# Second PSUM home for the scores of batch 1, new homes for the warm-up matmuls and for one down-projection tile, and a reordered start, routing and expert-tile hand-over

A Trainium2 kernel in raw Bass, reviewed for correctness before it was run.

## The reference

~~~python
import numpy as np
import jax
import jax.numpy as jnp
def _softmax(x, axis=-1):
    return jax.nn.softmax(x, axis=axis)
def _gelu(x):
    return jax.nn.gelu(x, approximate=True)
def _silu(x):
    return jax.nn.silu(x)
def _sigmoid(x):
    return jax.nn.sigmoid(x)
def _layernorm(x, axis=-1, eps=1e-05):
    m = jnp.mean(x, axis=axis, keepdims=True)
    v = jnp.var(x, axis=axis, keepdims=True)
    return (x - m) / jnp.sqrt(v + eps)
def _scatter_add(tgt, idx, src, axis=0):
    return tgt.at[idx].add(src)
def _segment_sum(src, seg, n):
    return jax.ops.segment_sum(src, seg, n)
kernel_name = 'mk_flamingo_gated_d1_seqx_r8_f60df6'
def setup_inputs(seed: int=0):
    np.random.seed(seed)
    _w = jnp.asarray
    def _rec_inputs():
        import jax
        import jax.numpy as jnp
        _rk = jax.random.key(seed)
        x = -0.0003929 + 0.9999 * jax.random.normal(jax.random.fold_in(_rk, 1), (16, 100, 128), jnp.float32)
        _lenS = 100 - jax.random.randint(jax.random.fold_in(_rk, 7), (16,), 0, max(1, 100 // 4) + 1, jnp.int32)
        _lenS2 = 1444 - jax.random.randint(jax.random.fold_in(_rk, 8), (16,), 0, max(1, 1444 // 4) + 1, jnp.int32)
        _ctx_1024P = jax.random.normal(jax.random.fold_in(_rk, 11), (16, 16, 128), jnp.float32)
        _ctx_1024c = jax.random.dirichlet(jax.random.fold_in(_rk, 511), 0.3 * jnp.ones((16,), jnp.float32), (16, 1444))
        _ctx_1024t = jnp.einsum('bsk,bkd->bsd', _ctx_1024c, _ctx_1024P)
        _ctx_1024t = _ctx_1024t * jax.lax.rsqrt(jnp.mean(jnp.square(_ctx_1024t)) + 1e-12) * 0.953939
        ctx_1024 = 2.81802e-05 + 1.00001 * (_ctx_1024t + 0.3 * jax.random.normal(jax.random.fold_in(_rk, 611), (16, 1444, 128), jnp.float32))
        _validS = jnp.arange(100)[None, :] < _lenS[:, None]
        _validS2 = jnp.arange(1444)[None, :] < _lenS2[:, None]
        _causal = jnp.tril(jnp.ones((100, 100), dtype=bool))
        mask_BxS2_fk0 = jnp.where(jnp.broadcast_to(_validS2[:, :], (16, 1444)), 0.0, 1.0).astype(jnp.float32)
        _g = jax.random.normal(jax.random.fold_in(_rk, 9001), (2, 1), jnp.float32)
        _g = jnp.sign(_g) * jnp.maximum(jnp.abs(_g), 1.0) + (_g == 0) * 1.0
        g_xattn = _g[0]
        g_ffn = _g[1]
        return (x, ctx_1024, mask_BxS2_fk0, g_xattn, g_ffn)
    x, ctx_1024, mask_BxS2_fk0, g_xattn, g_ffn = _rec_inputs()
    def _L0_xattn_setup():
        import jax, jax.numpy as jnp
        import numpy as np
        B, LQ, LK, D = (8, 256, 256, 128)
        key = jax.random.key(seed)
        k1, k2, k3, k4, k5 = jax.random.split(key, 5)
        inp = jax.random.normal(k1, (B, LQ, D), dtype=jnp.float32)
        memory = jax.random.normal(k2, (B, LK, D), dtype=jnp.float32)
        mask = (jax.random.uniform(k3, (B, LK)) < 0.15).astype(jnp.float32)
        w_input = jax.random.uniform(k4, (1, D), dtype=jnp.float32, minval=-1.0 / np.sqrt(D), maxval=1.0 / np.sqrt(D))
        dot_scale = jax.random.uniform(k5, (D,), dtype=jnp.float32, minval=0.0, maxval=1.0 / np.sqrt(D))
        return {'input': inp, 'memory': memory, 'mask': mask, 'w_input': w_input, 'dot_scale': dot_scale}
    _L0_xattn_all = _L0_xattn_setup()
    _L0_xattn_in = {k: v for k, v in _L0_xattn_all.items() if k in ('w_input', 'dot_scale')}
    del _L0_xattn_all
    def _L0_ffn_setup():
        import jax, jax.numpy as jnp
        import numpy as np
        B, S, D, F, E, TOPK = (4, 256, 128, 512, 8, 2)
        def _moe_forward(x, W_router, W_gate, W_up, W_down):
            logits = jnp.einsum('bsd,ed->bse', x, W_router)
            probs = jax.nn.softmax(logits, axis=-1)
            gates, indices = jax.lax.top_k(probs, TOPK)
            gates = gates / jnp.sum(gates, axis=-1, keepdims=True)
            weights = jnp.sum(gates[..., None] * jax.nn.one_hot(indices, E, dtype=x.dtype), axis=-2)
            weights_e = jnp.moveaxis(weights, -1, 0)
            def body(acc, params):
                wg, wu, wd, wt = params
                gate = jax.nn.silu(jnp.einsum('bsd,fd->bsf', x, wg))
                up = jnp.einsum('bsd,fd->bsf', x, wu)
                y = jnp.einsum('bsf,df->bsd', gate * up, wd)
                return (acc + wt[..., None] * y, None)
            out, _ = jax.lax.scan(body, jnp.zeros_like(x), (W_gate, W_up, W_down, weights_e))
            return out
        key = jax.random.key(seed)
        k1, k2, k3, k4, k5 = jax.random.split(key, 5)
        x = jax.random.normal(k1, (B, S, D), dtype=jnp.float32)
        W_router = jax.random.normal(k2, (E, D), dtype=jnp.float32) / np.sqrt(D)
        W_gate = jax.random.normal(k3, (E, F, D), dtype=jnp.float32) / np.sqrt(D)
        W_up = jax.random.normal(k4, (E, F, D), dtype=jnp.float32) / np.sqrt(D)
        W_down = jax.random.normal(k5, (E, D, F), dtype=jnp.float32) / np.sqrt(F)
        return {'x': x, 'W_router': W_router, 'W_gate': W_gate, 'W_up': W_up, 'W_down': W_down}
    _L0_ffn_all = _L0_ffn_setup()
    _L0_ffn_in = {k: v for k, v in _L0_ffn_all.items() if k in ('W_router', 'W_gate', 'W_up', 'W_down')}
    del _L0_ffn_all
    return {'x': x, 'ctx_1024': ctx_1024, 'mask_BxS2_fk0': mask_BxS2_fk0, 'g_xattn': g_xattn, 'g_ffn': g_ffn, 'L0_xattn_w_input': _L0_xattn_in['w_input'], 'L0_xattn_dot_scale': _L0_xattn_in['dot_scale'], 'L0_ffn_W_router': _L0_ffn_in['W_router'], 'L0_ffn_W_gate': _L0_ffn_in['W_gate'], 'L0_ffn_W_up': _L0_ffn_in['W_up'], 'L0_ffn_W_down': _L0_ffn_in['W_down']}
def reference(x, ctx_1024, mask_BxS2_fk0, g_xattn, g_ffn, L0_xattn_w_input, L0_xattn_dot_scale, L0_ffn_W_router, L0_ffn_W_gate, L0_ffn_W_up, L0_ffn_W_down):
    import jax
    import jax.numpy as jnp
    def _L0_xattn_ref(input, memory, mask, w_input, dot_scale):
        import jax, jax.numpy as jnp
        import numpy as np
        B, LQ, LK, D = (8, 256, 256, 128)
        input_dot = jnp.einsum('bqd,od->bqo', input, w_input)
        cross_dot = jnp.einsum('bqd,bkd->bqk', input * dot_scale, memory)
        att = input_dot + cross_dot - 1e+30 * mask[:, None, :]
        weight_one = jax.nn.softmax(att, axis=-1)
        output_one = jnp.einsum('bqk,bkd->bqd', weight_one, memory)
        return output_one
    def _L0_ffn_ref(x, W_router, W_gate, W_up, W_down):
        import jax, jax.numpy as jnp
        import numpy as np
        B, S, D, F, E, TOPK = (4, 256, 128, 512, 8, 2)
        def _moe_forward(x, W_router, W_gate, W_up, W_down):
            logits = jnp.einsum('bsd,ed->bse', x, W_router)
            probs = jax.nn.softmax(logits, axis=-1)
            gates, indices = jax.lax.top_k(probs, TOPK)
            gates = gates / jnp.sum(gates, axis=-1, keepdims=True)
            weights = jnp.sum(gates[..., None] * jax.nn.one_hot(indices, E, dtype=x.dtype), axis=-2)
            weights_e = jnp.moveaxis(weights, -1, 0)
            def body(acc, params):
                wg, wu, wd, wt = params
                gate = jax.nn.silu(jnp.einsum('bsd,fd->bsf', x, wg))
                up = jnp.einsum('bsd,fd->bsf', x, wu)
                y = jnp.einsum('bsf,df->bsd', gate * up, wd)
                return (acc + wt[..., None] * y, None)
            out, _ = jax.lax.scan(body, jnp.zeros_like(x), (W_gate, W_up, W_down, weights_e))
            return out
        return _moe_forward(x, W_router, W_gate, W_up, W_down)
    x = x + jnp.tanh(g_xattn[0]) * _L0_xattn_ref(_layernorm(x, axis=-1), ctx_1024, mask_BxS2_fk0, L0_xattn_w_input, L0_xattn_dot_scale)
    x = x + jnp.tanh(g_ffn[0]) * _L0_ffn_ref(_layernorm(x, axis=-1), L0_ffn_W_router, L0_ffn_W_gate, L0_ffn_W_up, L0_ffn_W_down)
    return x
_drawn_inputs = setup_inputs
def setup_inputs(seed=0):
    import zlib
    import numpy as np
    out = dict(_drawn_inputs(seed))
    spreads = {}
    factors = {}
    for name, (base, spread) in spreads.items():
        noise = np.random.default_rng([zlib.crc32(name.encode()), seed]).standard_normal(out[name].shape)
        drawn = base * np.exp(spread * noise) if base else spread * noise
        out[name] = jnp.asarray(drawn.astype(out[name].dtype))
    for name, factor in factors.items():
        out[name] = (out[name] * factor).astype(out[name].dtype)
    return out
~~~

## The kernel before

This version passed the check below.

Parts that the change does not touch are left out, as marked.

~~~python
from contextlib import ExitStack
import concourse.bass as bass
from concourse import mybir
ALU = mybir.AluOpType
ACT = mybir.ActivationFunctionType
F32 = mybir.dt.float32
F32R = mybir.dt.float32r
I32 = mybir.dt.int32
U32 = mybir.dt.uint32
X = mybir.AxisListType.X
P = 128
CHUNKS = 12
GROUPS = 3
GROUP = CHUNKS // GROUPS
RING = 4
CTX_RING = 3
W_RING = 3
COL_RING = 3
YRING = 8
NEG = -1e30
LOWEST = -3.0e38
EPS = 1e-5
EULER = 2.718281828459045
# ... lines 24 to 27 left out
PARTS = [(b, b + 2) for b in range(0, 16, 2)]
EARLY_PART = 4
EARLY = 8
REGION = 1792
ROUNDED = {4: (0,), 5: (1,), 6: (2, 3), 7: (4,), 8: (5, 6), 9: (7,), 10: (8, 9), 11: (10,), 12: (11, 12), 13: (13,),
           14: (14, 15)}
TAIL_ROWS = 384
def build(nc, x, ctx, ctx_cols, mask, w_input, w_small, w_experts, out):
    Q, B, D = x.shape
    K = ctx.shape[1]
    E = w_small.shape[1] - 3
    W = w_experts.shape[1]
    F = W // 3 // E
    FC = F // P
    UP, DOWN = E * F, 2 * E * F
    WC, DC = DOWN // B, E * F // B
    rows, starts = key_order(K)
    BODY = P * (CHUNKS - 1)
    TAIL = K - BODY
# ... lines 47 to 49 left out
    TOKENS = B * Q
    LAST = len(PARTS) - 1
    SURE = PARTS[EARLY_PART][1] * Q
    T = (2 * TOKENS + E * (P - 1)) // P
    ROW = D + 2
    DUMMY = E * REGION
    LATE = T - EARLY
    LOOP, LOOP_END = 3 * RING, T - RING
    assert REGION >= TOKENS + P and REGION >= (TOKENS + P - 1) // P * P
    assert EARLY * P <= 2 * SURE - E * (P - 1) + P - 1 and PARTS[-1][1] == B
    CUTS = 4
    MAIN = Q // 16 * 16
    WIDE = (Q + 15) // 16 * 16
    PIECES = 3
    PIECE = mask.shape[1] // PIECES
    LOW = 64
    assert PIECE == 512 and K <= PIECES * PIECE and B * PIECES <= LOW
    SPREAD = TAIL_ROWS // P
    assert TAIL_ROWS >= (TOKENS - PARTS[-2][1] * Q) + P - 1 and PARTS[-2][1] * Q + TAIL_ROWS <= REGION
    CUT = B // CUTS
    QUARTER = E * F // 4
    assert [c for b in sorted(ROUNDED) for c in ROUNDED[b]] == list(range(B))
    assert (LOOP_END - LOOP) % YRING == 0 and T % YRING == 0 and EARLY < LOOP and EARLY <= YRING
    slots = nc.dram_tensor("slots", [DUMMY + P, ROW], F32).ap()
    results = nc.dram_tensor("results", [2 * TOKENS + YRING * P, D], F32).ap()
    with ExitStack() as stack:
        def sb(name, shape, dt=F32):
            return stack.enter_context(nc.sbuf_tensor(name, shape, dt))
        def sem(name):
            return stack.enter_context(nc.semaphore(name))
        psum = stack.enter_context(nc.psum_tensor("psum", [P, 8, 512], F32))
        scores_ps = psum[:, 0:3, :].rearrange("p a n -> p (a n)")
        ring_ps = [psum[:, 3 + g, :] for g in range(GROUPS)]
        router_ps = psum[:, 6, :]
        attn_ps = psum[:, 7, :]
        rank_ps = psum[:, 2, 424:512]
        last_rank_ps = psum[:, 6, 2 * P:512]
        gate_ps = [psum[:, 0, :], psum[:, 2, :]]
        up_ps = [psum[:, 1, :], psum[:, 3, :]]
        hidT_ps = psum[:, 4, :]
        rowT_ps = psum[:, 5, 0:P]
        y_ps = psum[:, 7, 0:D]
        identity = sb("identity", [P, P])
        x_all = sb("x_all", [Q, B, D])
        zeros = sb("zeros", [Q, K])
        small = sb("small", [P, 3 + E])
        ds_col, gates_in, wr_sb = small[:, 0:1], small[:, 1:3], small[:, 3:3 + E]
        wi_rows = sb("wi_rows", [Q, D])
        weighed = sb("weighed", [Q, D])
        input_dot = sb("input_dot", [Q, 2])
        above = sb("above", [Q, 2])
        tanh_g = sb("tanh_g", [P, 2])
        w_raw = sb("w_raw", [P, W_RING, WC])
        w_hi = sb("w_hi", [P, DOWN], F32R)
        w_lo = sb("w_lo", [P, DOWN], F32R)
        w_down = sb("w_down", [P, E * F])
        ctx_sb = sb("ctx_sb", [P, CTX_RING, CHUNKS, D])
        ctxT = sb("ctxT", [P, COL_RING, K])
        scores = sb("scores", [P, K])
        probs = sb("probs", [P, K])
        probsT = sb("probsT", [P, CHUNKS, Q])
# ... lines 111 to 132 left out
        N = 2
        G = 2
# ... lines 135 to 195 left out
        X_GROUPS = [(0, 2), (2, 4), (4, 8), (8, 12), (12, 16)]
# ... lines 197 to 283 left out
        out_stored = sem("out_stored")
        def wait(eng, semaphore, value):
            if not isinstance(value, int) or value > 0:
                eng.wait_ge(semaphore, value)
        def apart(eng):
            eng.nop(nofuse=True)
        def over_tiles(eng, step, after=None):
            for n in range(LOOP):
                step(0, n)
                if after:
                    after(n)
            with eng.Fori(0, (LOOP_END - LOOP) // YRING) as i:
                for k in range(LOOP, LOOP + YRING):
                    step(i, k)
            for n in range(LOOP_END, T + 2):
                step(0, n)
        def pairs(j, m):
            return results[j * TOKENS:(j + 1) * TOKENS, :].rearrange("(q b) d -> q b d", b=B)[0:MAIN, m * CUT:(m + 1) * CUT, :]
        def last_pairs(j):
            return results[j * TOKENS:(j + 1) * TOKENS, :].rearrange("(q b) d -> q b d", b=B)[MAIN:Q, :, :]
        block = stack.enter_context(nc.Block())
        @block.sync
        def _(sp):
            def load_x(g):
                b0, b1 = X_GROUPS[g]
                if g < 2:
                    sp.dma_start(x_all[:, b0:b1, :], x[:, b0:b1, :]).then_inc(x_loaded[g], 16)
                else:
                    sp.dma_start(x_all[0:MAIN, b0:b1, :], x[0:MAIN, b0:b1, :]).then_inc(x_loaded[g], 16)
                    sp.dma_start(x_all[MAIN:Q, b0:b1, :], x[MAIN:Q, b0:b1, :]).then_inc(x_loaded[g], 16)
            def load_ctx(b):
# ... lines 315 to 317 left out
                sp.dma_start(ctx_sb[0:TAIL, s, CHUNKS - 1, :], ctx[b, BODY:K, :]).then_inc(ctx_loaded[s], 16)
            def load_cols(b):
                sp.dma_start(ctxT[:, b % COL_RING, :], ctx_cols[b, :, 0:K]).then_inc(col_loaded[b % COL_RING], 16)
            def load_weights(b):
                wait(sp, w_lo_done, b - W_RING + 1)
                sp.dma_start(w_raw[:, b % W_RING, :], w_experts[:, b * WC:(b + 1) * WC]).then_inc(w_loaded[b % W_RING], 16)
            def load_down(m):
                at = m * QUARTER
                sp.dma_start(w_down[:, at:at + QUARTER], w_experts[:, DOWN + at:DOWN + at + QUARTER]).then_inc(down_loaded, 16)
            pieces = mask.rearrange("b (t n) -> (b t) n", n=PIECE)
            load_x(0)
            sp.dma_start(mask_raw[0:B * PIECES, :], pieces).then_inc(mask_loaded, 16)
            sp.dma_start(mask_raw[B * PIECES:LOW, :], pieces[0:LOW - B * PIECES, :]).then_inc(mask_loaded, 16)
            sp.dma_start(mask_raw[LOW:mask_rows, :], pieces).then_inc(mask_loaded, 16)
            load_cols(0)
            load_x(1)
            load_cols(1)
            load_ctx(0)
            load_x(2)
            load_cols(2)
            load_ctx(1)
            sp.wait_ge(scores_raw, 1)
            load_cols(COL_RING)
            load_ctx(2)
            load_x(3)
            for b in range(1, B - 2):
                if b + COL_RING < B:
                    sp.wait_ge(scores_raw, b + 1)
                    load_cols(b + COL_RING)
                sp.wait_ge(scores_done, b + 1)
                for c in ROUNDED.get(b + 1, ()):
                    load_weights(c)
# ... lines 350 to 358 left out
            def load_rows(i, k):
                n = i * YRING + k
                if k == EARLY:
                    sp.wait_ge(late_ready, 1)
                    sp.wait_ge(empty_stored, 16)
                    sp.wait_ge(scattered[1], 16 * 2 * (B - PARTS[EARLY_PART][1]))
                wait(sp, hidden_done, n - YRING + 1)
                at = sp.value_load(tile_row[0:1, bass.ds(n, 1)], min_val=0, max_val=DUMMY)
                sp.dma_start(row_in[:, k % YRING, :], slots[bass.ds(at, P), :]).then_inc(row_loaded[k % YRING], 16)
            def clear_tail(e):
                at = sp.value_load(tail_row[0:1, e:e + 1], min_val=0, max_val=DUMMY - TAIL_ROWS)
# ... lines 370 to 396 left out
        def _(pool):
# ... lines 398 to 402 left out
            def root1(b0, b1):
                pool.wait_ge(mv1_done, b1)
                apart(pool)
                nc.gpsimd.tensor_scalar(var1[:, b0:b1], mv1[:, b0:b1, 1], EPS, None, ALU.add).then_inc(var1_done, b1 - b0)
                nc.gpsimd.tensor_scalar(back1[:, b0:b1], mv1[:, b0:b1, 0], -1.0, 0.0, ALU.mult, ALU.add).then_inc(back1_done, b1 - b0)
                pool.wait_ge(var1_done, b1)
                nc.gpsimd.tensor_tensor(rstd1[:, b0:b1], var1[:, b0:b1], power[:, 0:b1 - b0], ALU.pow).then_inc(rstd1_done, b1 - b0)
            def root2(b):
                s = b % 2
                pool.wait_ge(mv2_done, b + 1)
                apart(pool)
                nc.gpsimd.tensor_scalar(var2[:, s:s + 1], mv2[:, s, 1:2], EPS, None, ALU.add).then_inc(var2_done, 1)
                nc.gpsimd.tensor_scalar(back2[:, s:s + 1], mv2[:, s, 0:1], -1.0, 0.0, ALU.mult, ALU.add).then_inc(back2_done, 1)
                pool.wait_ge(var2_done, b + 1)
# ... lines 417 to 443 left out
            def normalise1(b):
                s = b % 2
                pool.wait_ge(rstd1_done, b + 1)
                wait(pool, qT_raw, b - 1)
                wait(pool, input_dot_done, b - 1)
                pool.wait_ge(back1_done, b + 1)
                nc.gpsimd.tensor_scalar(xn[:, s, :], x_all[:, b, :], back1[:, b:b + 1], rstd1[:, b:b + 1],
# ... lines 451 to 462 left out
            def last_gates():
                b0, b1 = PARTS[LAST]
                n = b1 - b0
                pool.wait_ge(gap_done, LAST + 1)
                chain(nc.gpsimd.tensor_tensor(ratio[:, b0:b1], euler[:, 0:n], gap[:, b0:b1], ALU.pow))
                chain(nc.gpsimd.tensor_scalar(den[:, 0:n], ratio[:, b0:b1], 1.0, None, ALU.add))
# ... lines 469 to 473 left out
            sent = [0, 0]
            def scatter(b):
                late = b >= PARTS[EARLY_PART][1]
                pool.wait_ge(placed, b // N + 1)
                if b < PARTS[LAST][0]:
                    pool.wait_ge(gates_done, b // N + 1)
                for j in range(2):
                    sent[late] += 16
                    nc.gpsimd.indirect_dma_start(slots, bass.IndirectOffsetOnAxis(ap=slot_i[:, b, j:j + 1], axis=0),
                                                 pair_rows[:, b, j, :], None).then_inc(scattered[late], 16)
            def pair_landed(late):
                pool.wait_ge(scattered[late], sent[late])
            nc.gpsimd.memset(power[:, :], -0.5)
            link(nc.gpsimd.memset(identity[:, :], 0.0))
            nc.gpsimd.affine_select(out=identity[:, :], in_=identity[:, :], compare_op=ALU.not_equal, fill=1.0,
                                    base=0, pattern=[[-1, P]], channel_multiplier=1).then_inc(identity_done, 1)
            root1(0, 2)
            normalise1(0)
            normalise1(1)
            link(nc.gpsimd.memset(empty[:, :, :], 0.0))
            nc.gpsimd.memset(empty[:, :, D + 1:D + 2], float(4 * TOKENS)).then_inc(empty_done, 1)
            root1(2, 4)
            tables()
            for b in range(B):
                if b == B - 1:
                    pair_landed(0)
                    scatter(b - 5)
                if b >= 2:
                    root2(b - 2)
                    normalise2(b - 2)
                if 5 <= b < B - 1:
                    scatter(b - 5)
                if b == 2 or b == 6 or b == 10:
                    root1(b + 2, b + 6)
                if b + 2 < B:
                    normalise1(b + 2)
            scatter(11)
            root2(B - 2)
            normalise2(B - 2)
            pair_landed(1)
            scatter(12)
            root2(B - 1)
            normalise2(B - 1)
            pair_landed(1)
            scatter(13)
            last_gates()
            pool.wait_ge(tails_stored, 16 * E)
            pair_landed(1)
            scatter(14)
            pair_landed(1)
            scatter(15)
            pair_landed(1)
            def scatter_result(i, k):
                n = i * YRING + k
                s = k % YRING
                pool.wait_ge(y_done, n + 1)
                pool.wait_ge(dest_done, n + 1)
                if k % 2 == 0 and k < LOOP_END:
                    wait(pool, y_stored[(k - 1) % YRING], i * 16 + 16 * ((k + YRING - 1) // YRING) if k else 0)
                apart(pool)
                nc.gpsimd.indirect_dma_start(results, bass.IndirectOffsetOnAxis(ap=dest[:, s:s + 1], axis=0),
                                             y_sb[:, s, :], None).then_inc(y_stored[s], 16)
            for n in range(LOOP):
                scatter_result(0, n)
# ... lines 538 to 543 left out
        def _(act):
            act.dma_start(small[:, :], w_small).then_inc(small_loaded, 16)
            act.dma_start(wi_rows[:, :], w_input.rearrange("o d -> (o d)").partition_broadcast(Q)).then_inc(wi_loaded, 16)
            def copy_qT(b):
                act.wait_ge(qT_raw, b + 1)
                nc.scalar.activation(qT[:, b % 2, :], ring_ps[0][:, GROUP * Q:GROUP * Q + Q],
                                     ACT.Identity, scale=ds_col).then_inc(qT_done, 1)
            def copy_probsT(b, g):
                act.wait_ge(probsT_raw, b * GROUPS + g + 1)
                n = rows[g * GROUP]
                nc.scalar.activation(probsT[0:n, g * GROUP:(g + 1) * GROUP, :],
                                     ring_ps[g][0:n, 0:GROUP * Q].rearrange("p (c q) -> p c q", c=GROUP),
                                     ACT.Copy).then_inc(probsT_done, 1)
            def copy_xn2T(b):
                act.wait_ge(xn2T_raw, b + 1)
                nc.scalar.activation(xn2T[:, :], router_ps[:, 0:Q], ACT.Copy).then_inc(xn2T_done, 1)
            def round_weights(b):
                act.wait_ge(w_loaded[b % W_RING], 16 * (b // W_RING + 1))
                apart(act)
                nc.scalar.activation(w_hi[:, b * WC:(b + 1) * WC], w_raw[:, b % W_RING, :], ACT.Copy).then_inc(w_hi_done, 1)
            def exp_gap(p):
                b0, b1 = PARTS[p]
# ... lines 566 to 587 left out
            act.wait_ge(mask_loaded, 48)
            nc.scalar.activation(mask_split[:, :], mask_raw, ACT.Copy, scale=NEG).then_inc(mask_hi_done, 1)
            copy_qT(0)
            for b in range(B):
                step(b)
            def rowT_high(i, k, source=rowT_ps):
                n = i * YRING + k
                act.wait_ge(rowT_raw, n + 1)
                nc.scalar.activation(rowT_hi[:, k % 2, :], source, ACT.Copy).then_inc(rowT_hi_done, 1)
            def tile_step(i, k):
                n = i * YRING + k
                if 0 < k and k + 1 < T and k != EARLY - 1:
                    rowT_high(i, k + 1)
                if k == 2:
                    copy_xn2T(B - 1)
                if k < T:
                    act.wait_ge(gate_up_raw, n + 1)
                    wait(act, hidden_done, n - 1)
                    nc.scalar.activation(silu[k % 2], gate_ps[k % 2], ACT.Silu).then_inc(silu_done, 1)
                if k == 0:
                    copy_xn2T(B - 2)
                if 0 <= k - 1 < T:
                    act.wait_ge(hidT_raw, n)
                    wait(act, y_raw, n - 2)
                    nc.scalar.activation(hidT[:, (k - 1) % 2, :], hidT_ps, ACT.Copy).then_inc(hidT_done, 1)
                if k == EARLY - 1:
                    rowT_high(i, k + 1)
                if k - 2 >= 0:
                    s = (k - 2) % YRING
                    act.wait_ge(y_raw, n - 1)
                    wait(act, y_stored[s], i * 16 + 16 * ((k - 2) // YRING))
                    nc.scalar.activation(y_sb[:, s, :], y_ps, ACT.Copy).then_inc(y_done, 1)
            rowT_high(0, 0, first_rowT_ps)
            copy_xn2T(B - 3)
            for g in range(GROUPS):
                copy_probsT(B - 1, g)
            exp_gap(LAST - 1)
            nc.scalar.activation(warm[:, :], ds_col, ACT.Silu)
            rowT_high(0, 1)
            over_tiles(act, tile_step)
            act.wait_ge(attn_raw, B)
# ... lines 629 to 639 left out
        def _(dve):
            def statistics1(b):
                s = b % 2
                for g, (b0, b1) in enumerate(X_GROUPS):
                    if b == b0:
                        dve.wait_ge(x_loaded[g], 16 if g < 2 else 32)
                nc.vector.bn_stats(stats1[:, s, :], x_all[:, b, :]).then_inc(stats1_done, 1)
                dve.wait_ge(stats1_done, b + 1)
# ... lines 648 to 655 left out
            def attention_gain(b):
# ... lines 657 to 659 left out
                if b == 0:
                    dve.wait_ge(tanh_done, 1)
                nc.vector.tensor_scalar(gain[:, :], recip[:, :], tanh_g[0:Q, 0:1], None, ALU.mult).then_inc(gain_done, 1)
            def residual(b):
                dve.wait_ge(gain_done, b + 1)
                dve.wait_ge(attn_raw, b + 1)
                nc.vector.scalar_tensor_tensor(out=x_all[:, b, :], in0=attn_ps[0:Q, 0:D], scalar=gain[:, :],
                                               in1=x_all[:, b, :], op0=ALU.mult, op1=ALU.add).then_inc(x2_done, 1)
            def statistics2(b):
# ... lines 669 to 676 left out
                dve.wait_ge(w_hi_done, b + 1)
                apart(dve)
                nc.vector.tensor_tensor(w_lo[:, b * WC:(b + 1) * WC], w_raw[:, b % W_RING, :],
                                        w_hi[:, b * WC:(b + 1) * WC].bitcast(F32), ALU.subtract).then_inc(w_lo_done, 1)
            def masked_max(b):
                s = slice(b % 2, b % 2 + 1)
                dve.wait_ge(scores_raw, b + 1)
                wait(dve, probs_done, b)
                apart(dve)
                nc.vector.tensor_tensor_reduce(out=scores[0:Q, :], in0=scores_ps[0:Q, 0:K], in1=zeros[:, :],
                                               scale=1.0, scalar=LOWEST, op0=ALU.add, op1=ALU.max,
                                               accum_out=rowmax[:, s]).then_inc(scores_done, 1)
                dve.wait_ge(scores_done, b + 1)
                dve.wait_ge(input_dot_done, b + 1)
                nc.vector.tensor_scalar(above[:, s], rowmax[:, s], input_dot[:, s], None, ALU.add).then_inc(above_done, 1)
                dve.wait_ge(above_done, b + 1)
                nc.vector.tensor_tensor(negmax[:, s], input_dot[:, s], above[:, s], ALU.subtract).then_inc(negmax_done, 1)
            linked = [0]
            def link(ins):
# ... lines 696 to 706 left out
            def choose(p):
# ... lines 708 to 715 left out
                dve.wait_ge(passed_done, p + 1)
            def gate_pair(p):
                b0, b1 = PARTS[p]
                dve.wait_ge(ratio_done, p + 1)
                nc.vector.tensor_scalar(gate_den[:, :], ratio[:, b0:b1], 1.0, None, ALU.add).then_inc(gate_den_done, 1)
                dve.wait_ge(gate_den_done, p + 1)
                nc.vector.reciprocal(gate_up1[:, :], gate_den[:, :]).then_inc(gate_inverse_done, 1)
                dve.wait_ge(gate_inverse_done, p + 1)
                nc.vector.tensor_scalar(pair_rows[:, b0:b1, 0, D], gate_up1[:, :], tanh_g[0:Q, 1:2], None, ALU.mult).then_inc(gate_first_done, 1)
                dve.wait_ge(gate_first_done, p + 1)
                nc.vector.tensor_tensor(pair_rows[:, b0:b1, 1, D], pair_rows[:, b0:b1, 0, D], ratio[:, b0:b1], ALU.mult).then_inc(gates_done, 1)
            def ranks_of(p):
                return (last_rank_ps if p >= LAST - 1 else rank_ps)[0:Q, 0:(N + 1) * E].rearrange("q (b e) -> q b e", e=E)
            def place(p):
# ... lines 730 to 739 left out
                nc.vector.tensor_tensor(slot[:, :, :, :], choice[:, p % 2, :, :, :],
                                        at[:, 0:N, :].unsqueeze(2).to_broadcast([Q, N, 2, E]), ALU.mult).then_inc(rank_done, 1)
                dve.wait_ge(rank_done, p + 1)
                with nc.allow_low_precision(reason="row numbers are whole and written as integers"):
                    nc.vector.tensor_reduce(slot_i[:, b0:b1, :], slot[:, :, :, :], axis=X, op=ALU.add).then_inc(placed, 1)
# ... lines 745 to 764 left out
            def tile_rows(late):
# ... lines 766 to 774 left out
                nc.vector.tensor_scalar(tile_row[:, t0:t0 + nt], tile_at[:, 0:nt], float(DUMMY), None,
                                        ALU.min).then_inc(late_ready if late else early_ready, 1)
            def tile_experts(late):
                nt = LATE if late else EARLY
                t0 = EARLY if late else 0
                link(nc.vector.tensor_reduce(tile_sum[:, 0:nt], reached[:, 0:nt, :], axis=X, op=ALU.add))
                nc.vector.tensor_scalar(tile_expert[:, t0:t0 + nt], tile_sum[:, 0:nt], float(E - 1), None,
                                        ALU.min).then_inc(experts_ready, 1)
            def step(b):
                if b >= 2:
# ... lines 785 to 792 left out
                if b + 1 < B:
                    weigh_input(b + 1)
                if 4 <= b and b % 2 == 0:
                    place((b - 4) // 2)
                if b == 1:
                    for t in range(4, 8):
                        statistics1(t)
                if 3 <= b and b + 5 < B:
                    statistics1(b + 5)
                if 2 <= b < B - 1:
                    top_two(b - 2)
                if 3 <= b < B - 1 and b % 2 == 1:
                    choose((b - 3) // 2)
                if b == 12:
                    tile_counts(False)
                    tile_runs(False)
                if b == 14:
                    tile_rows(False)
                    tile_experts(False)
                if 4 <= b and b % 2 == 0:
                    gate_pair((b - 4) // 2)
                for c in split[1:]:
                    split_weights(c)
            nc.vector.memset(zeros[:, :], 0.0)
            dve.wait_ge(identity_done, 1)
            nc.vector.tensor_tensor(select[:, :], identity[0:mask_rows, 0:B * PIECES], identity[0:mask_rows, LOW:mask_rows],
                                    ALU.add).then_inc(select_done, 1)
            statistics1(0)
            statistics1(1)
            dve.wait_ge(mask_hi_done, 1)
            apart(dve)
            nc.vector.scalar_tensor_tensor(out=mask_split[LOW:mask_rows, :], in0=mask_raw[LOW:mask_rows, :], scalar=NEG,
                                           in1=mask_split[LOW:mask_rows, :].bitcast(F32), op0=ALU.mult,
                                           op1=ALU.subtract).then_inc(mask_lo_done, 1)
            dve.wait_ge(wi_loaded, 16)
# ... lines 828 to 837 left out
            def tile_step(i, k):
# ... lines 839 to 841 left out
                if k < T:
                    o = k % YRING
                    wait(dve, y_stored[o], i * 16 + 16 * (k // YRING))
                    nc.vector.tensor_tensor(dest[:, o:o + 1], row_in[:, o, D + 1:D + 2], spare[:, o:o + 1], ALU.min).then_inc(dest_done, 1)
                if k == 1:
# ... lines 847 to 852 left out
                if k < T:
                    dve.wait_ge(silu_done, n + 1)
                    wait(dve, hidT_raw, n - 1)
                    nc.vector.scalar_tensor_tensor(out=hidden[k % 2], in0=silu[k % 2], scalar=row_in[:, o, D:D + 1],
                                                   in1=up_ps[k % 2], op0=ALU.mult, op1=ALU.mult).then_inc(hidden_done, 1)
# ... lines 858 to 888 left out
            top_two(B - 3)
            choose(LAST - 1)
            place(LAST - 1)
            gate_pair(LAST - 1)
            rowT_low(0, 1)
            over_tiles(dve, tile_step, between)
            dve.wait_ge(xn2_done, B)
            for m in range(CUTS):
                add_first(m)
            for m in range(CUTS):
                add_second(m)
        @block.tensor
        def _(pe):
            pe.wait_ge(identity_done, 1)
            def keep_warm(n):
                for _ in range(n):
                    nc.tensor.matmul(ring_ps[GROUPS - 1][:, (GROUP - 1) * Q:GROUP * Q], identity[:, :], identity[:, 0:Q], start=True, stop=True)
            def transpose_q(b):
                pe.wait_ge(xn_done, b + 1)
                nc.tensor.transpose(ring_ps[0][:, GROUP * Q:GROUP * Q + Q], xn[:, b % 2, :],
                                    identity[0:Q, 0:Q]).then_inc(qT_raw, 1)
            def add_mask(b):
                pe.wait_ge(select_done, 1)
                pe.wait_ge(mask_lo_done, 1)
                wait(pe, scores_done, b)
                wait(pe, rank_done, (b - 3) // 2)
                for t, n in enumerate(range(0, K, PIECE)):
                    m = min(PIECE, K - n)
                    nc.tensor.matmul(scores_ps[0:Q, n:n + m], select[:, b * PIECES + t:b * PIECES + t + 1].to_broadcast([mask_rows, Q]), mask_split[:, 0:m], start=True, stop=False)
            def score(b):
                if b > 0:
                    add_mask(b)
                pe.wait_ge(qT_done, b + 1)
                pe.wait_ge(col_loaded[b % COL_RING], 16 * (b // COL_RING + 1))
                wait(pe, scores_done, b)
                wait(pe, rank_done, (b - 3) // 2)
                for n in range(0, K, 512):
                    m = min(512, K - n)
                    last = nc.tensor.matmul(scores_ps[0:Q, n:n + m], qT[:, b % 2, :], ctxT[:, b % COL_RING, n:n + m],
                                            start=False, stop=True)
                last.then_inc(scores_raw, 1)
            def transpose_probs(b):
                pe.wait_ge(probs_done, b + 1)
                for g in range(GROUPS):
                    for c in range(g * GROUP, (g + 1) * GROUP):
                        at = (c - g * GROUP) * Q
                        last = nc.tensor.transpose(ring_ps[g][0:rows[c], at:at + Q],
                                                   probs[0:Q, starts[c]:starts[c] + rows[c]], identity[0:Q, 0:Q])
                    last.then_inc(probsT_raw, 1)
            def attend(b, first_group, last_group):
                wait(pe, x2_done, b)
                pe.wait_ge(ctx_loaded[b % CTX_RING], 32 * (b // CTX_RING + 1))
                for g in range(first_group, last_group):
                    pe.wait_ge(probsT_done, b * GROUPS + g + 1)
                    for c in range(g * GROUP, (g + 1) * GROUP):
                        last = nc.tensor.matmul(attn_ps[0:Q, 0:D], probsT[0:rows[c], c, :], ctx_sb[0:rows[c], b % CTX_RING, c, :],
                                                start=(c == 0), stop=(c == CHUNKS - 1))
                if last_group == GROUPS:
                    last.then_inc(attn_raw, 1)
            def transpose_xn2(b):
                wait(pe, logits_done, b)
                pe.wait_ge(xn2_done, b + 1)
                nc.tensor.transpose(router_ps[:, 0:Q], pair_rows[:, b, 0, 0:D], identity[0:Q, 0:Q]).then_inc(xn2T_raw, 1)
            def route(b):
                if b == 0:
                    pe.wait_ge(small_loaded, 16)
                pe.wait_ge(xn2T_done, b + 1)
                nc.tensor.matmul(router_ps[0:Q, P:P + E], xn2T[:, :], wr_sb, start=True, stop=True).then_inc(logits_raw, 1)
            def ranks(p):
                b0, b1 = PARTS[p]
# ... lines 959 to 961 left out
                else:
                    pe.wait_ge(scores_done, min(b1 + 3, B))
                out_ps = (last_rank_ps if p >= LAST - 1 else rank_ps)[0:Q, 0:(N + 1) * E]
                nc.tensor.matmul(out_ps, before[:, :], chosen[:, p, 0:N + 1, :].rearrange("q b e -> q (b e)"),
                                 start=True, stop=False)
                nc.tensor.matmul(out_ps, ones[:, :], passed[:, b0:b1 + 1, :].rearrange("q b e -> q (b e)"),
                                 start=False, stop=True).then_inc(rank_raw, 1)
            def step(b):
                score(b)
                if b >= 1:
                    transpose_probs(b - 1)
# ... lines 973 to 977 left out
                    transpose_q(b + 1)
                if 2 <= b < B - 1:
                    route(b - 2)
                if b >= 1:
                    attend(b - 1, 1, 2)
                if 4 <= b and b % 2 == 0:
                    ranks((b - 4) // 2)
                if b >= 1:
                    attend(b - 1, 2, GROUPS)
            keep_warm(10)
            add_mask(0)
            transpose_q(0)
            keep_warm(2)
            for b in range(B):
                step(b)
            def transpose_rows(i, k, into=rowT_ps):
                n = i * YRING + k
                pe.wait_ge(row_loaded[k % YRING], i * 16 + 16 * (k // YRING + 1))
                wait(pe, rowT_lo_done, n)
                nc.tensor.transpose(into, row_in[:, k % YRING, 0:D], identity[:, :]).then_inc(rowT_raw, 1)
            def gate_up(i, k):
                n = i * YRING + k
                o = k % 2
                e = pe.value_load(tile_expert[0:1, bass.ds(n, 1)], min_val=0, max_val=E - 1)
                pe.wait_ge(rowT_lo_done, n + 1)
                wait(pe, hidden_done, n - 1)
                for ps, col in ((gate_ps[o], 0), (up_ps[o], UP)):
                    hi, lo = (w[:, bass.ds(e * F + col, F)] for w in (w_hi, w_lo))
                    nc.tensor.matmul(ps, rowT_hi[:, o, :], hi, start=True, stop=False)
                    nc.tensor.matmul(ps, rowT_hi[:, o, :], lo, start=False, stop=False)
                    last = nc.tensor.matmul(ps, rowT_lo[:, o, :], hi, start=False, stop=True)
                last.then_inc(gate_up_raw, 1)
            def transpose_hidden(i, k):
                n = i * YRING + k
                pe.wait_ge(hidden_done, n + 1)
                wait(pe, hidT_done, n)
                for c in range(FC):
                    last = nc.tensor.transpose(hidT_ps[:, c * P:(c + 1) * P], hidden[k % 2][:, c * P:(c + 1) * P], identity[:, :])
                last.then_inc(hidT_raw, 1)
            def down(i, k):
                n = i * YRING + k
                o = k % 2
                e = pe.value_load(tile_expert[0:1, bass.ds(n, 1)], min_val=0, max_val=E - 1)
                pe.wait_ge(hidT_done, n + 1)
                wait(pe, y_done, n)
                for c in range(FC):
                    last = nc.tensor.matmul(y_ps, hidT[:, o, c * P:(c + 1) * P], w_down[:, bass.ds(e * F + c * P, P)],
                                            start=(c == 0), stop=(c == FC - 1))
                last.then_inc(y_raw, 1)
            def tile_step(i, k):
                if k == 0:
                    pe.wait_ge(rank_done, LAST)
                    transpose_xn2(B - 2)
                if 0 < k and k + 1 < T and k != EARLY - 1:
                    transpose_rows(i, k + 1)
                if k == EARLY:
                    pe.wait_ge(experts_ready, 2)
                if 0 < k < T:
                    gate_up(i, k)
                if k == 1:
                    route(B - 2)
                if k == 2:
                    transpose_xn2(B - 1)
                if 0 <= k - 1 < T:
                    transpose_hidden(i, k - 1)
                if k == EARLY - 1:
                    transpose_rows(i, k + 1)
                if k == 2:
                    route(B - 1)
                    pe.wait_ge(x2_done, B)
                    pe.wait_ge(down_loaded, 16 * 4)
                if k == 3:
                    ranks(LAST)
                if k - 2 >= 0:
                    down(i, k - 2)
            pe.wait_ge(scores_done, B)
            transpose_rows(0, 0, first_rowT_ps)
            transpose_xn2(B - 3)
            transpose_probs(B - 1)
            route(B - 3)
            pe.wait_ge(experts_ready, 1)
            pe.wait_ge(w_lo_done, B)
            gate_up(0, 0)
            ranks(LAST - 1)
            pe.wait_ge(probsT_done, B * GROUPS)
            transpose_rows(0, 1)
            attend(B - 1, 0, GROUPS)
            over_tiles(pe, tile_step)
_IN = ["x", "ctx", "ctx_cols", "mask", "w_input", "w_small", "w_experts"]
def kernel(**inputs):
    import numpy as np
    import concourse.bacc as bacc
# ... lines 1070 to 1072 left out
    K = mask.shape[1]
    rows, _ = key_order(K)
    order = np.concatenate([np.arange(P) * (CHUNKS - 1) + c for c in range(CHUNKS - 1)] + [np.arange(P * (CHUNKS - 1), K)])
    E, F, D = a["L0_ffn_W_gate"].shape
# ... lines 1077 to 1093 left out
    for name in _IN:
        v = np.ascontiguousarray(laid[name])
        arrays[f"in_{name}"] = v
        args.append(nc.dram_tensor(f"in_{name}", v.shape, mybir.dt.from_np(v.dtype), kind="ExternalInput").ap())
    out = nc.dram_tensor("out_0", laid["x"].shape, F32, kind="ExternalOutput").ap()
# ... lines 1099 to 1102 left out
~~~

## The change

The change shortens the stalls at both ends of the kernel. Batch 1's scores get the three ring banks, so the tensor engine need not wait for the row maximum of batch 0. Batch 0 multiplies its scores before its mask arrives, and the warm-up matmuls move to the attention bank to leave the ring free. In the expert phase, tile T-2 writes its result to the idle router bank and expert numbers are loaded ahead of waits; before it, some vector work is spread over neighbouring steps and some pool work is reordered within a step.

~~~diff
--- before.py
+++ after.py
@@ -79,8 +79,9 @@
             return stack.enter_context(nc.semaphore(name))
         psum = stack.enter_context(nc.psum_tensor("psum", [P, 8, 512], F32))
         scores_ps = psum[:, 0:3, :].rearrange("p a n -> p (a n)")
         ring_ps = [psum[:, 3 + g, :] for g in range(GROUPS)]
+        second_scores_ps = psum[:, 3:6, :].rearrange("p a n -> p (a n)")
         router_ps = psum[:, 6, :]
         attn_ps = psum[:, 7, :]
         rank_ps = psum[:, 2, 424:512]
         last_rank_ps = psum[:, 6, 2 * P:512]
@@ -88,8 +89,9 @@
         up_ps = [psum[:, 1, :], psum[:, 3, :]]
         hidT_ps = psum[:, 4, :]
         rowT_ps = psum[:, 5, 0:P]
         y_ps = psum[:, 7, 0:D]
+        other_y_ps = psum[:, 6, 0:D]
         identity = sb("identity", [P, P])
         x_all = sb("x_all", [Q, B, D])
         zeros = sb("zeros", [Q, K])
         small = sb("small", [P, 3 + E])
@@ -296,8 +298,12 @@
                 for k in range(LOOP, LOOP + YRING):
                     step(i, k)
             for n in range(LOOP_END, T + 2):
                 step(0, n)
+        def scores_home(b):
+            return second_scores_ps if b == 1 else scores_ps
+        def y_home(k):
+            return other_y_ps if k == T - 2 else y_ps
         def pairs(j, m):
             return results[j * TOKENS:(j + 1) * TOKENS, :].rearrange("(q b) d -> q b d", b=B)[0:MAIN, m * CUT:(m + 1) * CUT, :]
         def last_pairs(j):
             return results[j * TOKENS:(j + 1) * TOKENS, :].rearrange("(q b) d -> q b d", b=B)[MAIN:Q, :, :]
@@ -325,12 +331,12 @@
                 at = m * QUARTER
                 sp.dma_start(w_down[:, at:at + QUARTER], w_experts[:, DOWN + at:DOWN + at + QUARTER]).then_inc(down_loaded, 16)
             pieces = mask.rearrange("b (t n) -> (b t) n", n=PIECE)
             load_x(0)
+            load_cols(0)
             sp.dma_start(mask_raw[0:B * PIECES, :], pieces).then_inc(mask_loaded, 16)
             sp.dma_start(mask_raw[B * PIECES:LOW, :], pieces[0:LOW - B * PIECES, :]).then_inc(mask_loaded, 16)
             sp.dma_start(mask_raw[LOW:mask_rows, :], pieces).then_inc(mask_loaded, 16)
-            load_cols(0)
             load_x(1)
             load_cols(1)
             load_ctx(0)
             load_x(2)
@@ -494,15 +500,14 @@
             nc.gpsimd.memset(empty[:, :, D + 1:D + 2], float(4 * TOKENS)).then_inc(empty_done, 1)
             root1(2, 4)
             tables()
             for b in range(B):
-                if b == B - 1:
-                    pair_landed(0)
-                    scatter(b - 5)
                 if b >= 2:
                     root2(b - 2)
                     normalise2(b - 2)
-                if 5 <= b < B - 1:
+                if b == B - 1:
+                    pair_landed(0)
+                if 5 <= b:
                     scatter(b - 5)
                 if b == 2 or b == 6 or b == 10:
                     root1(b + 2, b + 6)
                 if b + 2 < B:
@@ -609,15 +614,15 @@
                 if 0 <= k - 1 < T:
                     act.wait_ge(hidT_raw, n)
                     wait(act, y_raw, n - 2)
                     nc.scalar.activation(hidT[:, (k - 1) % 2, :], hidT_ps, ACT.Copy).then_inc(hidT_done, 1)
-                if k == EARLY - 1:
-                    rowT_high(i, k + 1)
                 if k - 2 >= 0:
                     s = (k - 2) % YRING
                     act.wait_ge(y_raw, n - 1)
                     wait(act, y_stored[s], i * 16 + 16 * ((k - 2) // YRING))
-                    nc.scalar.activation(y_sb[:, s, :], y_ps, ACT.Copy).then_inc(y_done, 1)
+                    nc.scalar.activation(y_sb[:, s, :], y_home(k - 2), ACT.Copy).then_inc(y_done, 1)
+                if k == EARLY - 1:
+                    rowT_high(i, k + 1)
             rowT_high(0, 0, first_rowT_ps)
             copy_xn2T(B - 3)
             for g in range(GROUPS):
                 copy_probsT(B - 1, g)
@@ -682,9 +687,9 @@
                 s = slice(b % 2, b % 2 + 1)
                 dve.wait_ge(scores_raw, b + 1)
                 wait(dve, probs_done, b)
                 apart(dve)
-                nc.vector.tensor_tensor_reduce(out=scores[0:Q, :], in0=scores_ps[0:Q, 0:K], in1=zeros[:, :],
+                nc.vector.tensor_tensor_reduce(out=scores[0:Q, :], in0=scores_home(b)[0:Q, 0:K], in1=zeros[:, :],
                                                scale=1.0, scalar=LOWEST, op0=ALU.add, op1=ALU.max,
                                                accum_out=rowmax[:, s]).then_inc(scores_done, 1)
                 dve.wait_ge(scores_done, b + 1)
                 dve.wait_ge(input_dot_done, b + 1)
@@ -802,16 +807,18 @@
                 if 2 <= b < B - 1:
                     top_two(b - 2)
                 if 3 <= b < B - 1 and b % 2 == 1:
                     choose((b - 3) // 2)
+                if 4 <= b and b % 2 == 0:
+                    gate_pair((b - 4) // 2)
                 if b == 12:
                     tile_counts(False)
+                if b == 13:
                     tile_runs(False)
                 if b == 14:
                     tile_rows(False)
+                if b == 15:
                     tile_experts(False)
-                if 4 <= b and b % 2 == 0:
-                    gate_pair((b - 4) // 2)
                 for c in split[1:]:
                     split_weights(c)
             nc.vector.memset(zeros[:, :], 0.0)
             dve.wait_ge(identity_done, 1)
@@ -901,34 +908,46 @@
         def _(pe):
             pe.wait_ge(identity_done, 1)
             def keep_warm(n):
                 for _ in range(n):
-                    nc.tensor.matmul(ring_ps[GROUPS - 1][:, (GROUP - 1) * Q:GROUP * Q], identity[:, :], identity[:, 0:Q], start=True, stop=True)
+                    nc.tensor.matmul(attn_ps[:, 0:Q], identity[:, :], identity[:, 0:Q], start=True, stop=True)
             def transpose_q(b):
                 pe.wait_ge(xn_done, b + 1)
                 nc.tensor.transpose(ring_ps[0][:, GROUP * Q:GROUP * Q + Q], xn[:, b % 2, :],
                                     identity[0:Q, 0:Q]).then_inc(qT_raw, 1)
-            def add_mask(b):
+            def add_mask(b, start):
                 pe.wait_ge(select_done, 1)
                 pe.wait_ge(mask_lo_done, 1)
-                wait(pe, scores_done, b)
-                wait(pe, rank_done, (b - 3) // 2)
                 for t, n in enumerate(range(0, K, PIECE)):
                     m = min(PIECE, K - n)
-                    nc.tensor.matmul(scores_ps[0:Q, n:n + m], select[:, b * PIECES + t:b * PIECES + t + 1].to_broadcast([mask_rows, Q]), mask_split[:, 0:m], start=True, stop=False)
-            def score(b):
-                if b > 0:
-                    add_mask(b)
+                    last = nc.tensor.matmul(scores_home(b)[0:Q, n:n + m],
+                                            select[:, b * PIECES + t:b * PIECES + t + 1].to_broadcast([mask_rows, Q]),
+                                            mask_split[:, 0:m], start=start, stop=not start)
+                return last
+            def add_scores(b, start):
                 pe.wait_ge(qT_done, b + 1)
                 pe.wait_ge(col_loaded[b % COL_RING], 16 * (b // COL_RING + 1))
-                wait(pe, scores_done, b)
-                wait(pe, rank_done, (b - 3) // 2)
                 for n in range(0, K, 512):
                     m = min(512, K - n)
-                    last = nc.tensor.matmul(scores_ps[0:Q, n:n + m], qT[:, b % 2, :], ctxT[:, b % COL_RING, n:n + m],
-                                            start=False, stop=True)
-                last.then_inc(scores_raw, 1)
+                    last = nc.tensor.matmul(scores_home(b)[0:Q, n:n + m], qT[:, b % 2, :], ctxT[:, b % COL_RING, n:n + m],
+                                            start=start, stop=not start)
+                return last
+            def score(b):
+                if b == 0:
+                    add_scores(0, True)
+                    add_mask(0, False).then_inc(scores_raw, 1)
+                    return
+                if b == 1:
+                    pe.wait_ge(qT_done, 2)
+                else:
+                    pe.wait_ge(scores_done, b)
+                    wait(pe, rank_done, (b - 3) // 2)
+                add_mask(b, True)
+                add_scores(b, False).then_inc(scores_raw, 1)
             def transpose_probs(b):
+                if b == 0:
+                    keep_warm(8)
+                    pe.wait_ge(scores_done, 2)
                 pe.wait_ge(probs_done, b + 1)
                 for g in range(GROUPS):
                     for c in range(g * GROUP, (g + 1) * GROUP):
                         at = (c - g * GROUP) * Q
@@ -983,23 +1002,24 @@
                 if 4 <= b and b % 2 == 0:
                     ranks((b - 4) // 2)
                 if b >= 1:
                     attend(b - 1, 2, GROUPS)
-            keep_warm(10)
-            add_mask(0)
+            keep_warm(11)
             transpose_q(0)
-            keep_warm(2)
+            keep_warm(1)
             for b in range(B):
                 step(b)
             def transpose_rows(i, k, into=rowT_ps):
                 n = i * YRING + k
                 pe.wait_ge(row_loaded[k % YRING], i * 16 + 16 * (k // YRING + 1))
                 wait(pe, rowT_lo_done, n)
                 nc.tensor.transpose(into, row_in[:, k % YRING, 0:D], identity[:, :]).then_inc(rowT_raw, 1)
-            def gate_up(i, k):
+            def expert_of(i, k):
+                return pe.value_load(tile_expert[0:1, bass.ds(i * YRING + k, 1)], min_val=0, max_val=E - 1)
+            def gate_up(i, k, e=None):
                 n = i * YRING + k
                 o = k % 2
-                e = pe.value_load(tile_expert[0:1, bass.ds(n, 1)], min_val=0, max_val=E - 1)
+                e = expert_of(i, k) if e is None else e
                 pe.wait_ge(rowT_lo_done, n + 1)
                 wait(pe, hidden_done, n - 1)
                 for ps, col in ((gate_ps[o], 0), (up_ps[o], UP)):
                     hi, lo = (w[:, bass.ds(e * F + col, F)] for w in (w_hi, w_lo))
@@ -1013,16 +1033,21 @@
                 wait(pe, hidT_done, n)
                 for c in range(FC):
                     last = nc.tensor.transpose(hidT_ps[:, c * P:(c + 1) * P], hidden[k % 2][:, c * P:(c + 1) * P], identity[:, :])
                 last.then_inc(hidT_raw, 1)
-            def down(i, k):
+            def down(i, k, e=None):
                 n = i * YRING + k
                 o = k % 2
-                e = pe.value_load(tile_expert[0:1, bass.ds(n, 1)], min_val=0, max_val=E - 1)
+                e = expert_of(i, k) if e is None else e
                 pe.wait_ge(hidT_done, n + 1)
-                wait(pe, y_done, n)
+                if k == T - 2:
+                    pe.wait_ge(rank_done, LAST + 1)
+                elif k == T - 1:
+                    pe.wait_ge(y_done, T - 2)
+                else:
+                    wait(pe, y_done, n)
                 for c in range(FC):
-                    last = nc.tensor.matmul(y_ps, hidT[:, o, c * P:(c + 1) * P], w_down[:, bass.ds(e * F + c * P, P)],
+                    last = nc.tensor.matmul(y_home(k), hidT[:, o, c * P:(c + 1) * P], w_down[:, bass.ds(e * F + c * P, P)],
                                             start=(c == 0), stop=(c == FC - 1))
                 last.then_inc(y_raw, 1)
             def tile_step(i, k):
                 if k == 0:
@@ -1039,26 +1064,28 @@
                 if k == 2:
                     transpose_xn2(B - 1)
                 if 0 <= k - 1 < T:
                     transpose_hidden(i, k - 1)
-                if k == EARLY - 1:
-                    transpose_rows(i, k + 1)
+                e = expert_of(i, k - 2) if k in (2, 3) else None
                 if k == 2:
                     route(B - 1)
                     pe.wait_ge(x2_done, B)
                     pe.wait_ge(down_loaded, 16 * 4)
                 if k == 3:
                     ranks(LAST)
                 if k - 2 >= 0:
-                    down(i, k - 2)
+                    down(i, k - 2, e)
+                if k == EARLY - 1:
+                    transpose_rows(i, k + 1)
             pe.wait_ge(scores_done, B)
             transpose_rows(0, 0, first_rowT_ps)
             transpose_xn2(B - 3)
+            pe.wait_ge(experts_ready, 1)
+            first = expert_of(0, 0)
             transpose_probs(B - 1)
             route(B - 3)
-            pe.wait_ge(experts_ready, 1)
             pe.wait_ge(w_lo_done, B)
-            gate_up(0, 0)
+            gate_up(0, 0, first)
             ranks(LAST - 1)
             pe.wait_ge(probsT_done, B * GROUPS)
             transpose_rows(0, 1)
             attend(B - 1, 0, GROUPS)
~~~

## The check

The check is the build for the chip, then a run in the instruction-level simulator with its race detector on. The run must end, and the outputs must be finite and agree with the reference within bounds. The ways it can end:

A. it passes
B. a data race: two accesses to the same memory (SBUF, PSUM or DRAM) that nothing orders, a PSUM bank conflict among them
C. a semaphore race: a wait that different increments can meet, or an increment or clear that is not ordered with a wait and can change what the wait sees
D. deadlock or hang: instructions wait on each other for ever, whether the build finds the cycle, the simulator stops, or the run times out
E. NaN or inf turns up in an output or on the way
F. wrong values: finite, but they differ from the reference by more than the check allows
G. a read of memory that was never written or still holds another tile's data, or an access out of bounds
H. the build refuses the kernel: no space, an operand or instruction that the hardware rules do not allow, or a check of the builder such as low-precision accumulation
I. the chip stops the program with an error

## The review, before the run

**Warm-up region and the ring copy (least trusted).** `copy_probsT(b, g)` reads `ring_ps[g][0:n, 0:GROUP * Q]` with `n = rows[g * GROUP]`.
- For g = 2, n is rows[8]. The layout (`BODY = P * (CHUNKS - 1)`, `TAIL = K - BODY`) gives 128 rows to chunks 0–10 and 1444 − 1408 = 36 to chunk 11. The copy therefore reads bank 5, partitions 0–127, columns 0–399.
- `transpose_probs` writes `ring_ps[g][0:rows[c], at:at + Q]`. Chunks 8–10 fill columns 0–299 on all 128 partitions. Chunk 11 fills columns 300–399 on partitions 0–35 only.
- The old `keep_warm` wrote `ring_ps[GROUPS - 1][:, (GROUP - 1) * Q:GROUP * Q]`, which is bank 5, columns 300–399, all 128 partitions. It covered the gap exactly.
- The new one writes `attn_ps[:, 0:Q]`, bank 7. The only new writer of the gap is batch 1's scores, `scores_home(b)[0:Q, ...]`, which covers partitions 0–99.
- Partitions 100–127, columns 300–399 of bank 5 have no writer in the shown code before `copy_probsT(0, 2)`. `rowT_ps` comes much later and covers only columns 0–127.

The stale values would not reach the output, because `attend` takes `probsT[0:rows[c], c, :]`, 36 rows for chunk 11. The ScalarE copy still reads 28 × 100 words that nothing wrote, and they are NaN in the simulator. This suspicion stays open.

**Second scores home, banks 3–5.**
- Before the write, `pe.wait_ge(qT_done, 2)` closes ScalarE's reads of bank 3.
- After it, `pe.wait_ge(scores_done, 2)` in `transpose_probs(0)` closes VectorE's read. The eight warm matmuls before that wait go to bank 7, which has no reader yet.
- The `tensor_tensor_reduce` of `masked_max(1)`, which raises `scores_done` 2, waits only for `scores_raw` 2 and `probs_done` 1, and neither depends on `attend(0)`. No cycle found.
- `score(2)` waits `scores_done` 2, so banks 0–2 are free.

**Accumulation flags.** Batch 0 runs scores with start, then mask without. Later batches do the reverse. Both halves cover the same 512-column pieces, so each bank has one opening matmul, as the Trainium skill's page "PSUM — Partial Sum Buffer" requires. `scores_raw` sits on the last matmul in both orders. Adding the mask last gives the same masked and unmasked values.

**`other_y_ps`, bank 6.**
- T = (3200 + 1016) // 128 = 32, so only tile 30 uses it. The loop body passes tile indices 10–17 to `y_home`, never 30.
- `rank_done` 8 orders it after the last router and rank reads.
- `down(31)` waits `y_done` 30, so tile 29 has left `y_ps`. ScalarE's `y_home(k - 2)` matches at k = 32.

**Tile 8 hand-over.** PE now runs `down(5)` then `transpose_rows(8)`. ScalarE copies y(5) then runs `rowT_high(8)`. The orders agree, and `down(5)` needs only `hidT_done` 6 and `y_done` 5, both from step 6.

**Expert loads.** `first` follows `experts_ready` 1, which VectorE raises in step 15 without needing the later `transpose_probs(15)`. The loads at k = 2 and 3 read early columns, already published.

**Vector and pool order.** `gate_pair` precedes the tile tables, which do not feed it. `tile_runs` at step 13 still precedes `place(5)` at step 14. Some temporaries are not shown, so a small doubt remains. Pool's `scatter(10)` still follows `pair_landed(0)`, and `root2(13)` does not depend on it.

**Sync order.** `load_cols(0)` only moves ahead of the mask loads, and its semaphore is separate.

The ring copy is the likely first failure: a read of never-written PSUM, possibly reported as a NaN on the way. It passes only if the simulator lets unused NaN words be copied.

A 11%, B 3%, C 1%, D 3%, E 34%, F 1%, G 45%, H 1%, I 1%.
Forecast: G.

## The result

The version read memory that it had not written, or went out of bounds.

~~~text
RuntimeError: Attempt to read data for psum tensor psum (id: 1) accessed memory that's partially uninitialized
~~~

## The repair

A later version passed the same check. Against the failing version:

~~~diff
--- before.py
+++ after.py
@@ -901,21 +901,21 @@
             over_tiles(dve, tile_step, between)
             dve.wait_ge(xn2_done, B)
             for m in range(CUTS):
                 add_first(m)
             for m in range(CUTS):
                 add_second(m)
         @block.tensor
         def _(pe):
             pe.wait_ge(identity_done, 1)
-            def keep_warm(n):
+            def keep_warm(n, into=ring_ps[GROUPS - 1][:, (GROUP - 1) * Q:GROUP * Q]):
                 for _ in range(n):
-                    nc.tensor.matmul(attn_ps[:, 0:Q], identity[:, :], identity[:, 0:Q], start=True, stop=True)
+                    nc.tensor.matmul(into, identity[:, :], identity[:, 0:Q], start=True, stop=True)
             def transpose_q(b):
                 pe.wait_ge(xn_done, b + 1)
                 nc.tensor.transpose(ring_ps[0][:, GROUP * Q:GROUP * Q + Q], xn[:, b % 2, :],
                                     identity[0:Q, 0:Q]).then_inc(qT_raw, 1)
             def add_mask(b, start):
                 pe.wait_ge(select_done, 1)
                 pe.wait_ge(mask_lo_done, 1)
                 for t, n in enumerate(range(0, K, PIECE)):
                     m = min(PIECE, K - n)
@@ -939,19 +939,19 @@
                 if b == 1:
                     pe.wait_ge(qT_done, 2)
                 else:
                     pe.wait_ge(scores_done, b)
                     wait(pe, rank_done, (b - 3) // 2)
                 add_mask(b, True)
                 add_scores(b, False).then_inc(scores_raw, 1)
             def transpose_probs(b):
                 if b == 0:
-                    keep_warm(8)
+                    keep_warm(8, attn_ps[:, 0:Q])
                     pe.wait_ge(scores_done, 2)
                 pe.wait_ge(probs_done, b + 1)
                 for g in range(GROUPS):
                     for c in range(g * GROUP, (g + 1) * GROUP):
                         at = (c - g * GROUP) * Q
                         last = nc.tensor.transpose(ring_ps[g][0:rows[c], at:at + Q],
                                                    probs[0:Q, starts[c]:starts[c] + rows[c]], identity[0:Q, 0:Q])
                     last.then_inc(probsT_raw, 1)
             def attend(b, first_group, last_group):
~~~

## Which parts matter

Each of these was run through the same check:

- only the part of the repair at lines 910 to 912 (from `def keep_warm(n):`) of the failing version: failed with a data race ("PsumBankConflict: PSUM bank conflict (core 0): DVE READ(psum) and the earlier PE WRITE(psum) both use PSUM bank 5, partitions 0-31, and nothing orders them: the earlier instruction is PE instruction #34 and engine DVE is only synchronized with PE instructions through #26. Two engines may not access one 2048-byte PSUM bank within the same 32-partition quadrant at the same time, reads included and whether or not their bytes overlap (here partitions 0-127 on PE and 0-99 on DVE): the bank is one single-ported RAM per partition and the hardware does not arbit")

## Why

The cause is the new target of the warm-up matmuls. Before the change they wrote `ring_ps[GROUPS - 1][:, (GROUP - 1) * Q:GROUP * Q]`. With GROUPS = 3, GROUP = 4 and Q = 100, that is bank 5, columns 300 to 399, on all 128 partitions. The change sends them to `attn_ps[:, 0:Q]`, which is bank 7.

One reader relied on those writes. `copy_probsT(b, g)` takes `n = rows[g * GROUP]` and reads `ring_ps[g][0:n, 0:GROUP * Q]`. For g = 2, n comes from chunk 8, which has 128 rows, so the copy reads 128 partitions by 400 columns of bank 5. `transpose_probs` writes `ring_ps[g][0:rows[c], at:at + Q]`:

- Chunks 8, 9 and 10 fill columns 0 to 299 on 128 partitions.
- Chunk 11 holds the tail of 1444 − 11 × 128 = 36 keys, so it fills columns 300 to 399 on partitions 0 to 35 only.

Batch 1's scores also pass through bank 5. They hold 1444 − 1024 = 420 columns there, but only on partitions 0 to 99. On partitions 100 to 127, columns 300 to 399 have no writer in the shown code before `copy_probsT(0, 2)`. Part of the operand is therefore written and part is not, which fits the message "partially uninitialized".

The message names neither bank nor instruction. The repair supplies the bank. Its only effect on the failing version is that the twelve opening warm-ups, `keep_warm(11)` and `keep_warm(1)`, write bank 5 again, and with that the kernel passes. The partitions and the reading copy follow from the code.

The first hunk, the default `into=ring_ps[GROUPS - 1][:, (GROUP - 1) * Q:GROUP * Q]`, puts the missing words back. It does not suffice alone. `transpose_probs(0)` also calls `keep_warm(8)`, ahead of `pe.wait_ge(scores_done, 2)`, while VectorE may still be reading batch 1's scores from banks 3 to 5 in `masked_max(1)`. With the default target, those eight matmuls can write bank 5 during that read, since nothing orders the two.

The partial run reports exactly this. Counting matmuls and transposes from the top:

- 11 warm-ups, 1 transpose and 1 warm-up make 13.
- `score(0)` adds 6, giving 19.
- `transpose_q(1)` gives 20.
- `score(1)` adds 6, giving 26.
- The eight warm-ups are 27 to 34.

The report names #34 as the writer and #26 as the last instruction VectorE had waited for. The count assumes that the lines left out of `step` issue nothing there in trips 0 and 1.

The second hunk, `keep_warm(8, attn_ps[:, 0:Q])`, leaves those eight in bank 7, where the failing version already had them. It is needed only because the first hunk changed the default. The second hunk alone was not run.

The partial run stops at a conflict that comes before `copy_probsT(0, 2)` in the program. It therefore does not itself show the read cured; only the full repair does.

The repair does not narrow the copy. ScalarE still reads 92 partitions that chunk 11's transpose never fills, and on the last 28 it finds warm-up products. Nothing shown uses them, because `attend` takes `probsT[0:rows[c], c, :]`. The repair restores the old accidental initialisation. A separate copy of chunk 11 limited to 36 partitions would remove the dependence; not run.

## On a chip

On the shown code this fault would do no harm on a chip: the copied words land in rows of `probsT` that `attend` does not read, since it slices `0:rows[c]`. The Trainium skill's page "PSUM — Partial Sum Buffer" says that PSUM keeps whatever earlier kernels left, so the copy would move stale or zero words. This rests on that page and on the shown code, in which no other reader of those rows appears.

## The review in hindsight

The review named the cause and the right letter. The deciding step was to take the row count of the copy from the group's first chunk and compare it with the writers chunk by chunk: "Chunk 11 fills columns 300–399 on partitions 0–35 only." It then asked what had filled the rest until now and found the old `keep_warm` region. It also allowed for batch 1's scores on partitions 0 to 99, which left the exact 28 partitions.

It was right that the eight warm-ups before `pe.wait_ge(scores_done, 2)` are safe because they go to bank 7. The partial run confirms that bank 5 would not have been safe for them.

One wording is loose. It says "The stale values would not reach the output", while no instruction of the kernel had written those words, as its next sentence states ("words that nothing wrote"). The conclusion does not depend on it.

## What to carry to other kernels

When a change moves a dummy or warm-up write, look for readers that depended on it as an initialisation. Compare every wide copy with its writers by partition and column, above all where the last chunk is short and the copy takes its height from the first. Before putting such a write back, check who else uses the bank at each call. Here one target was right for the opening calls and a PSUM bank conflict for the later one.
